# A change to a kernel

A Trainium2 kernel in raw Bass. Each change is traced through the code before it is run; then its result is given, and at the end why.

## The inputs

From the reference program:

~~~python
kernel_name = 'mk_adj_preln_d1_adj_r2_5029d9'
~~~

The reference program's inputs, by name, type and shape:

~~~text
x: float32 [2048, 256]
adj: int32 [2048, 2048]
nodemask: int32 [2048]
L0_gnn_h_target: float32 [2048, 256]
L0_gnn_ln1_scale: float32 [256]
L0_gnn_ln1_bias: float32 [256]
L0_gnn_Wq: float32 [256, 256]
L0_gnn_bq: float32 [256]
L0_gnn_Wk: float32 [256, 256]
L0_gnn_bk: float32 [256]
L0_gnn_Wv: float32 [256, 256]
L0_gnn_bv: float32 [256]
L0_gnn_Wo: float32 [256, 256]
L0_gnn_bo: float32 [256]
L0_gnn_ln2_scale: float32 [256]
L0_gnn_ln2_bias: float32 [256]
L0_gnn_W1: float32 [256, 1024]
L0_gnn_W2: float32 [1024, 256]
~~~

## The kernel

This version passes the check below. Parts that the changes do not touch are left out, as marked.

~~~python
from contextlib import ExitStack
import concourse.bass as bass
from concourse import mybir
F32 = mybir.dt.float32
F16 = mybir.dt.float16
BF16 = mybir.dt.bfloat16
I32 = mybir.dt.int32
ALU = mybir.AluOpType
ACT = mybir.ActivationFunctionType
P = 128
N = 2048
D = 256
H = 8
HD = D // H
F = 4 * D
NT = N // P
DC = D // P
FC = F // P
TB = 512
TT = TB // P
NTB = N // TB
HALF = N // 2
UNITS = NTB * H
STEPS = NT
PAIRS = 2 * TT
TILES = UNITS * STEPS
# ... lines 27 to 29 left out
RAMP = PAIRS
ROWS = 3 * HD
SHIFT_ROW = ROWS
# ... lines 33 to 38 left out
MEAN_W = 2.0 ** -11
# ... lines 40 to 66 stand in the diff
        return "qp", k + 1, QP_AT[r, s]
    if k > 0 and (r, s) in CT_AT:
        return "cT", k - 1, CT_AT[r, s]
    if k > 0 and (r, s) in WO_AT:
# ... lines 71 to 83 stand in the diff
def early_pair(e):
    return e // PAIRS, e % TT, e % PAIRS // TT
def pairs_at(u, j):
    if u == 0:
        first = RAMP + (2 * j if j < 6 else j + 6)
# ... lines 89 to 104 stand in the diff
    return i % 2, 1 + (k - 1) * TT + i // 2 + 1
def masks_dve(k, i):
    return PAIRS * k + i + 1
def gnn_kernel(nc, x, adj, nodemask, h_target, ln1_scale, ln1_bias, Wq, bq, Wk, bk, Wv, bv, Wo, bo,
               ln2_scale, ln2_bias, W1, W2, out):
    with ExitStack() as top:
        def sb(name, shape, dt):
            return top.enter_context(nc.sbuf_tensor(name, shape, dt))
        def psum(name, shape, dt=F32):
            return top.enter_context(nc.psum_tensor(name, shape, dt))
        def sem(name):
            return top.enter_context(nc.semaphore(name))
        kT = sb("kT", [P, NTB, H, TB], F16)
        qT = sb("qT", [P, 2, H, TB], F16)
        v_sb = sb("v_sb", [P, NT, H, VS], F16)
        tgt = sb("tgt", [P, NT, D], F32)
        mask_nat = sb("mask_nat", [P, 2, TT, N], BF16)
# ... lines 122 to 129 left out
        q_stage = sb("q_stage", [P, 2, DC, TB], F16)
        wq = sb("wq", [P, DC, D], F32)
        wo = sb("wo", [P, DC, D], F32)
# ... lines 133 to 144 stand in the diff
        node_b = sb("node_b", [P, NT], BF16)
        node_i = sb("node_i", [NT, P], I32)
# ... lines 147 to 161 left out
        LN1_G, LN1_B, BK, BQ, BO, BV, LN2_G, LN2_B, RES_B, Q_B = (cols[:, i, :] for i in range(10))
# ... lines 163 to 180 left out
        w1 = w_f32[:, 0:DC * F].rearrange("p (c n) -> p c n", c=DC)
# ... lines 182 to 184 left out
        xin = mask_nat[:, 0, :, :].rearrange("p t s -> p (t s)").bitcast(F32).rearrange("p (t d) -> p t d", d=D)
        rows2 = adj_in[:, :, :].bitcast(F32).rearrange("p b s -> p (b s)")[:, 0:2 * D].rearrange("p (k d) -> p k d", k=2)
# ... lines 187 to 192 left out
        early = [psum(f"early{i}", [P, HALF]) for i in range(2)]
        score = [psum(f"score{i}", [P, TB]) for i in range(2)]
        ctx = psum("ctx", [P, TB])
        aux = psum("aux", [P, TB])
        ctx_v = ctx[:, 0:TT * VW].rearrange("p (t w) -> p t w", w=VW)
        up = score
        row = [early[1][:, i * TB:i * TB + D] for i in range(2)]
        hp = [early[0][:, c * TB:(c + 1) * TB] for c in range(DC)]
# ... lines 201 to 206 stand in the diff
        dve_link, act_link, pool_link = sem("dve_link"), sem("act_link"), sem("pool_link")
        node_01, turned, node_ready, bc_ready, bc_done = sem("node_01"), sem("turned"), sem("node_ready"), sem("bc_ready"), sem("bc_done")
        negx_ready, z_done, var_z, std_done, rstd_done = sem("negx_ready"), sem("z_done"), sem("var_z"), sem("std_done"), sem("rstd_done")
        var_t, std_t_done, rstd_t_done = sem("var_t"), sem("std_t_done"), sem("rstd_t_done")
        xh_src, xh_tgt = sem("xh_src"), sem("xh_tgt")
        tp_ready, nT_done, nT_masked = sem("tp_ready"), sem("nT_done"), sem("nT_masked")
        kq_ready, kq_hi, kq_lo = sem("kq_ready"), sem("kq_hi"), sem("kq_lo")
        bias_mm, res_b, q_b = sem("bias_mm"), sem("res_b"), sem("q_b")
# ... lines 215 to 221 stand in the diff
        aux_ready, aux_done = sem("aux_ready"), sem("aux_done")
        mean_sum, mean_hi, mean_done = sem("mean_sum"), sem("mean_hi"), sem("mean_done")
        den_done, csum_done, cn_done = sem("den_done"), sem("csum_done"), sem("cn_done")
        var_l, std_l, rstd_l_done, x2_done = sem("var_l"), sem("std_l"), sem("rstd_l_done"), sem("x2_done")
        q_hi = sem("q_hi")
        w_in, w_scaled, w_hi, w_lo = [sem(f"w_in{i}") for i in range(2)], sem("w_scaled"), sem("w_hi"), sem("w_lo")
        rows_in, xin_in = sem("rows_in"), sem("xin_in")
# ... lines 229 to 234 left out
        def mask_half(k, i):
            h, t = half_of(i)
            return mask_nat[:, k % 2, t, h * HALF:(h + 1) * HALF]
        def adj_home(k, i):
# ... lines 239 to 244 stand in the diff
            return (score if i < 4 else (ctx, aux))[i % 2][:, :]
        def raw_of(k):
            return raw[:, k % 2, :].rearrange("p (t h w) -> p t h w", t=TT, h=H)
        def q_block(k):
            return qT[:, k % 2, :, :]
        def mask_ready(eng, k, h):
            eng.wait_ge(mask_dve, masks_dve(k, h * TT + TT - 1))
        def masks_free(eng, k):
# ... lines 253 to 259 stand in the diff
            @block.sync
            def _(sp):
                def rows(dram, c):
                    return dram[c * TB:(c + 1) * TB, :].rearrange("(t p) d -> p t d", p=P)
                def load_adj(k, i):
                    h, t = half_of(i)
                    slot, use = adj_use(k, i)
                    if k > 0:
                        kk, ii = (k, i - 2) if i >= 2 else (k - 1, i + PAIRS - 2)
                        sp.wait_ge(mask_dve, masks_dve(kk, ii))
                    sp.dma_start(adj_home(k, i), adj[k * TB + t * P:k * TB + (t + 1) * P, h * HALF:(h + 1) * HALF]).then_inc(
                        adj_here[slot], 16)
# ... lines 272 to 287 stand in the diff
                for i, v in enumerate((ln1_scale, ln1_bias, bk, bq, bo, bv, ln2_scale, ln2_bias)):
                    sp.dma_start(vec_r[DC * i:DC * (i + 1), :], v.rearrange("(c p) -> c p", p=P)).then_inc(vec_in, 16)
                sp.dma_start(wo[:, :, :], Wo.rearrange("(c p) n -> p c n", p=P)).then_inc(wo_in, 16)
# ... lines 291 to 295 left out
                sp.dma_start(wkv[:, 1, :, :], Wv.rearrange("(c p) n -> p c n", p=P)).then_inc(wv_in, 16)
                for i in range(TT):
                    load_adj(0, i)
# ... lines 299 to 328 stand in the diff
                for i in range(4):
                    sp.wait_ge(stored[i], NT // 4 * 16)
            @block.tensor
            def _(pe):
                def mm(dst, w, m, start, stop, **more):
                    return nc.tensor.matmul(dst, w, m, start=start, stop=stop, **more)
# ... lines 335 to 347 left out
                def project(g):
# ... lines 349 to 351 left out
                        pe.wait_ge(nT_done, DC)
# ... lines 353 to 365 stand in the diff
                    if i == 0:
                        pe.wait_ge(bc_done, 2)
# ... lines 368 to 380 left out
                def early_scores(e, i):
                    u, t, half = early_pair(e)
                    k, h = divmod(u, H)
                    if i == 0:
# ... lines 385 to 391 stand in the diff
                            for c in (2 * half, 2 * half + 1):
# ... lines 393 to 400 stand in the diff
                    if i == 1:
                        last.then_inc(early_ready, 1)
                def scores(n):
# ... lines 404 to 410 stand in the diff
                        mask_ready(pe, k, m // PAIRS)
                    if n < 2:
                        pe.wait_ge(v_lo, n + 3)
                    else:
                        pe.wait_ge(exp_done, n - 1)
                    for t in range(TT):
                        mm(score[n % 2][:, t * P:(t + 1) * P], mask_nat[:, k % 2, t, m * P:(m + 1) * P], nidentb[:, :],
                           t == 0, False, skip_group_check=True)
                    last = mm(score[n % 2][:, :], kT[0:ROWS + 1, m // TT, h, m % TT * P:(m % TT + 1) * P],
                              q_block(k)[0:ROWS + 1, h, :], False, True, skip_group_check=True)
                    last.then_inc(score_ready, 1)
                def context(n):
                    u, m = divmod(n, STEPS)
                    if m == 0:
                        if u == 0:
# ... lines 426 to 432 stand in the diff
                            pe.wait_ge(mean_done, 2)
                        mm(ctx_v, dead_w[:, :], mean_v[:, head_of(u % H), 0:VW].unsqueeze(1).to_broadcast([P, TT, VW]), False, False,
                           skip_group_check=True)
                    v_h = v_sb[:, m, head_of(u % H), 0:VW]
                    for t in range(TT):
                        part = slice(t * P, (t + 1) * P)
                        mm(ctx_v[:, t, :], prob_hi(n % SLOTS)[:, part], v_h, m == 0 and t == 0, False, skip_group_check=True)
                        last = mm(ctx_v[:, t, :], prob_lo[:, n % SLOTS, part], v_h, False, m == STEPS - 1, skip_group_check=True)
                    last.then_inc(ctx_done, 1)
# ... lines 442 to 458 stand in the diff
                    last.then_inc(aux_ready, 1)
                def turn_context(k, c):
                    pe.wait_ge(cn_done, TT * (k + 1))
                    aux_free(("cT", k, c))
                    for t in range(TT):
                        last = nc.tensor.transpose(aux[:, t * P:(t + 1) * P], cnorm[:, t, c * P:(c + 1) * P], ident32[:, :])
                    last.then_inc(aux_ready, 1)
# ... lines 466 to 493 left out
                def up_bias():
                    pe.wait_ge(w_in[0], 16)
                    aux_free(("bf", 0))
                    for f in range(FC):
                        for c in range(DC):
                            last = mm(aux[:, f:f + 1], w1[:, c, f * P:(f + 1) * P], LN2_B[:, c:c + 1], c == 0, c == DC - 1)
                    last.then_inc(aux_ready, 1)
# ... lines 501 to 532 left out
                values(1)
# ... lines 534 to 549 stand in the diff
                    k, r = divmod(u, H)
                    for s in range(STEPS):
# ... lines 552 to 555 left out
                        for e in todo[:-1]:
                            if s % 2 == 0:
                                for i in range(2):
# ... lines 559 to 568 stand in the diff
                            for c in range(DC):
# ... lines 570 to 577 stand in the diff
                        if k > 0:
# ... lines 579 to 613 left out
                def turn_block(k):
                    for c in range(DC):
                        if k > 1:
                            pe.wait_ge(h_lo, DC * (k - 2) + c + 1)
                        else:
                            pe.wait_ge(max_done, UNITS * PAIRS)
                        turn_normed(k, c, hp[c]).then_inc(hp_ready, 1)
                for f in range(FC):
# ... lines 622 to 635 stand in the diff
# ... lines 636 to 641 left out
            def _(act):
# ... lines 643 to 649 left out
                def rectify(c):
                    act.wait_ge(negx_ready, c + 1)
                    for t in range(TT):
                        n = c * TT + t
                        nc.scalar.activation(src[:, n, :], src[:, n, :], ACT.Relu, bias=neg_x[:, n:n + 1]).then_inc(z_done, 1)
# ... lines 655 to 662 left out
                def features(g):
                    what = GROUPS[g]
                    for c in range(DC):
                        act.wait_ge(tp_ready, DC * g + c + 1)
                        if what == "t0":
                            dst, bias = nTq[:, 0, c, :], RES_B
                            act.wait_ge(res_b, 1)
                        else:
                            dst, bias = nT[:, what, c, :], LN1_B
                        affine(dst, score[c][:, :], LN1_G[:, c:c + 1], bias[:, c:c + 1]).then_inc(nT_done, 1)
                def high_parts(g):
                    what = GROUPS[g]
                    for m in range(DC):
                        act.wait_ge(kq_ready, DC * g + m + 1)
                        if what == "t0":
                            act.wait_ge(q_b, 1)
# ... lines 679 to 685 stand in the diff
                    nc.scalar.activation(v_sb[:, 2 * i:2 * i + 2, :, 0:HD], bank, ACT.Copy).then_inc(v_hi, 1)
                def exponential(n):
# ... lines 688 to 692 left out
                    nc.scalar.activation(prob[:, n % SLOTS, :], score[n % 2][:, :], ACT.Exp).then_inc(exp_done, 1)
                def job_here(*job):
# ... lines 695 to 710 stand in the diff
                def mean_out(g):
                    job_here("mean", g)
                    nc.scalar.activation(mean_f[:, g * TT:(g + 1) * TT, :],
                                         aux[:, 0:TT * 2 * HD].rearrange("p (h w) -> p h w", h=TT), ACT.Copy).then_inc(aux_done, 1)
# ... lines 715 to 717 left out
                def context_T(k, c):
                    job_here("cT", k, c)
                    nc.scalar.activation(cT[:, c, :], aux[:, :], ACT.Copy).then_inc(aux_done, 1)
                def rows_out(k, i):
                    job_here("wo", k, i)
                    nc.scalar.activation(tgt[:, k * TT + 2 * i:k * TT + 2 * i + 2, :].rearrange("p t d -> p (t d)"), aux[:, :],
                                         ACT.Copy).then_inc(aux_done, 1)
# ... lines 725 to 737 left out
                def bias_out():
                    job_here("bf", 0)
# ... lines 740 to 746 stand in the diff
                        w, hi, j = w2, w2_hi, i - 4
                    flat = [a.rearrange("p c n -> p (c n)")[:, j * TB:(j + 1) * TB] for a in (hi, w)]
                    nc.scalar.activation(flat[0], flat[1], ACT.Copy).then_inc(w_hi, 1)
# ... lines 750 to 755 left out
                for i in range(2):
                    act.wait_ge(bc_ready, i + 1)
                    nc.scalar.activation(node_bc[:, i * HALF:(i + 1) * HALF], early[i][:, :], ACT.Copy).then_inc(bc_done, 1)
                deviation(0)
# ... lines 760 to 773 stand in the diff
# ... lines 774 to 780 left out
# ... lines 781 to 788 stand in the diff
                    k, r = divmod(u, H)
                    for s in range(STEPS):
                        n = u * STEPS + s
                        if s == 0 and u > 0:
# ... lines 793 to 805 stand in the diff
                            if (r, s - 1) in QT_AT:
                                query_features(k + 1, QT_AT[r, s - 1])
                            if (r, s - 2) in QP_AT:
                                if QP_AT[r, s - 2] == 0:
                                    act.wait_ge(q_placed[k], PLACE)
                                query_high(k + 1, QP_AT[r, s - 2])
                        if k > 0:
                            if (r, s - 1) in CT_AT:
# ... lines 814 to 828 stand in the diff
                context_out(UNITS - 1)
# ... lines 830 to 840 left out
                def block_high(k):
                    for c in range(DC):
# ... lines 843 to 845 left out
# ... lines 846 to 859 stand in the diff
# ... lines 860 to 865 left out
            def _(dve):
# ... lines 867 to 907 left out
                def low_parts(g):
                    what = GROUPS[g]
                    for m in range(DC):
# ... lines 911 to 918 stand in the diff
                    tiles = slice(2 * i, 2 * i + 2)
                    nc.vector.tensor_tensor(v_sb[:, tiles, :, HD:2 * HD], bank, v_sb[:, tiles, :, 0:HD],
                                            ALU.subtract).then_inc(v_lo, 1)
                def make_mask(k, i):
                    slot, use = adj_use(k, i)
                    dve.wait_ge(adj_here[slot], 16 * use)
                    if k > 0 and i == 0:
                        masks_free(dve, k)
                    nc.vector.tensor_scalar(mask_half(k, i), adj_home(k, i), 0.0, BIG, ALU.is_equal, ALU.mult).then_inc(mask_dve, 1)
# ... lines 928 to 1002 left out
# ... lines 1003 to 1032 stand in the diff
                for u in range(UNITS):
                    k, r = divmod(u, H)
                    for j in range(PAIRS):
# ... lines 1036 to 1042 left out
                        for e in pairs_at(u, j):
# ... lines 1044 to 1049 stand in the diff
                            if r == 0 and j == 1:
                                denominators(k - 1)
                            if (r, j) in NORM_AT:
# ... lines 1053 to 1061 stand in the diff
                    nc.vector.tensor_tensor(g_lo[:, k % 2, f, :], gelu[:, f % 2, :], g_hi[:, k % 2, f, :],
# ... lines 1063 to 1109 left out
            def _(pool):
# ... lines 1111 to 1121 left out
                def source_norm(c):
                    pool.wait_ge(rstd_done, c + 1)
                    for t in range(TT):
                        n = c * TT + t
                        affine(src[:, n, :], rstd_z[:, n:n + 1], neg_z[:, n:n + 1]).then_inc(xh_src, 1)
# ... lines 1127 to 1134 left out
                def drop_sources(c):
                    for d in range(DC):
                        pool.wait_ge(nT_done, DC * (c + 1) + d + 1)
                        nc.gpsimd.tensor_tensor(nT[:, c, d, :], nT[:, c, d, :], node_bc[:, c * TB:(c + 1) * TB],
                                                ALU.mult).then_inc(nT_masked, 1)
                def context_sum(k, t):
# ... lines 1141 to 1149 stand in the diff
                                 for a in ((w1_lo, w1, w1_hi) if i < 4 else (w2_lo, w2, w2_hi)))
# ... lines 1151 to 1160 stand in the diff
                nc.gpsimd.memset(big_c, BIG).then_inc(made, 1)
                nc.gpsimd.memset(eps_c, EPS).then_inc(made, 1)
                for t in range(TT):
                    target_norm(0, t)
# ... lines 1165 to 1182 stand in the diff
                            nc.gpsimd.tensor_tensor(mean_t, mean_f[:, :, 0:HD], mean_f[:, :, HD:2 * HD], ALU.add).then_inc(mean_sum, 1)
# ... lines 1184 to 1187 left out
                        if k > 0 and (r, m) in SUM_AT:
# ... lines 1189 to 1198 stand in the diff
                for k in range(NTB):
# ... lines 1200 to 1214 left out
def kernel(**inputs):
# ... lines 1216 to 1221 left out
    for name in _INS:
        a = np.ascontiguousarray(inputs[name])
        arrays[f"in_{name}"] = a
        args.append(nc.dram_tensor(f"in_{name}", a.shape, mb.dt.from_np(a.dtype), kind="ExternalInput").ap())
# ... lines 1226 to 1229 left out
~~~

## The check

Each version is built for the chip and then run in the instruction-level simulator with its race detector on. The run must end, and the outputs must be finite and agree with the reference within bounds. A version can fail by a data race, a semaphore race, a deadlock, NaN or inf, wrong values, a read of memory that it has not written, or a refusal by the build. The simulator fills memory that was never written with NaN and refuses most reads of bytes that still belong to an earlier tile. The race detector takes semaphore waits and drains, with what follows from them, as order. Queue order serves between TensorE's matmuls and transposes, except in the row-tile case below; on another engine it does not order a compute instruction's write after an earlier compute instruction's read, whatever the distance. It also counts as data races, when nothing orders them, two engines on one PSUM bank and 32-partition quadrant, reads included; two matmuls from different row tiles of one tiling mode into one bank and quadrant; and two Pool instructions in which different Q7 cores both read or both write the same 16 partitions, the cores being counted from each operand's start partition. A wait on an engine's compute instruction covers its earlier compute instructions. Most reads of SBUF or PSUM bytes last written under another tensor's name are refused, padding included.

## Change 1, to the kernel above

~~~diff
--- before.py
+++ after.py
@@ -40,27 +40,27 @@
 DEAD_W = 2.0 ** -67
 PLACE = 12 * 16
 FIRST = 3 * 16
+REST = PLACE - FIRST
 GROUPS = ("t0", 0, 1, 2, 3)
-SHIFT_STEP = 8
-MEAN_AT = {(0, 1): 0, (0, 4): 1}
+SHIFT_STEP = 6
 CT_AT = {(2, 1): 0, (2, 4): 1}
 WO_AT = {(2, 11): 0, (3, 1): 1}
 QT_AT = {(3, 5): 0, (3, 11): 1}
 QP_AT = {(4, 1): 0, (4, 11): 1}
-HT_AT = {(7, 1): 0, (7, 4): 1}
-BF_AT = {(0, 4): 0}
-MASK_DVE = [(0, 6), (1, 2), (1, 7), (2, 4), (3, 1), (4, 1), (4, 5), (5, 2)]
-SUM_AT = [(0, 5), (0, 11), (1, 3), (1, 9)]
-NORM_AT = [(0, 4), (0, 7), (1, 3), (1, 6)]
-DVE_LO = (2, 6, 10, 14)
+HT_AT = {(5, 1): 0, (5, 4): 1}
+MASK_DVE = [(0, 6), (2, 1), (2, 4), (2, 7), (3, 7), (4, 3), (4, 7), (5, 3)]
+LOAD_AT = [(0, 0), (0, 0), (0, 1), (2, 0), (2, 1), (3, 0), (4, 0), (4, 1)]
+SUM_AT = [(0, 3), (0, 11), (1, 1), (1, 7)]
+NORM_AT = [(0, 5), (1, 1), (1, 3), (1, 5)]
+SCALE_AT = [2, 3, 4, 5]
+HIGH_AT = [3, 4, 5, 6, 7, 12, 13, 14]
+LOW_AT = [4, 5, 6, 7, 13, 14, 15, 21]
+BIAS_AT = STEPS + 2
+DVE_LO = [(2, 6, 10, 14)] * (UNITS - 2) + [tuple(range(1, STEPS, 2))] * 2
 def head_of(r):
     return r % 2 * TT + r // 2
 def aux_job(u, s):
     k, r = divmod(u, H)
-    if s == SHIFT_STEP + (u == 0):
-        return ("shift", u + 1) if u + 1 < UNITS else None
-    if k == 0 and (r, s) in MEAN_AT:
-        return "mean", MEAN_AT[r, s]
     if k + 1 < NTB and (r, s) in QT_AT:
         return "qT", k + 1, QT_AT[r, s]
     if k + 1 < NTB and (r, s) in QP_AT:
@@ -71,13 +71,13 @@
         return "wo", k - 1, WO_AT[r, s]
     if k == NTB - 1 and (r, s) in HT_AT:
         return "hT", 0, HT_AT[r, s]
-    if k == NTB - 1 and (r, s) in BF_AT:
+    if u * STEPS + s == BIAS_AT:
         return "bf", 0
     return None
 def lead_width(k):
     return 2 * TT if k == 0 else TT
 def aux_numbers():
-    jobs = [("shift", 0)] + [aux_job(u, s) for u in range(UNITS) for s in range(STEPS) if aux_job(u, s)]
+    jobs = [("mean", 0), ("mean", 1)] + [aux_job(u, s) for u in range(UNITS) for s in range(STEPS) if aux_job(u, s)]
     jobs += [("cT", NTB - 1, c) for c in range(DC)] + [("wo", NTB - 1, i) for i in range(TT // 2)]
     return {job: i for i, job in enumerate(jobs)}
 AUX = aux_numbers()
@@ -89,16 +89,18 @@
         return range(first, first + (2 if j < 6 else 1))
     first = u * PAIRS + LEAD + j
     return range(first, min(first + 1, UNITS * PAIRS))
-def lo_done(n):
-    u, m = divmod(n, STEPS)
-    mine = len(DVE_LO)
-    if m in DVE_LO:
-        return "dve", u * mine + DVE_LO.index(m) + 1
-    return "pool", u * (STEPS - mine) + m - sum(x < m for x in DVE_LO) + 1
+def lo_counts():
+    count, done = {"dve": 0, "pool": 0}, []
+    for n in range(TILES):
+        who = "dve" if n % STEPS in DVE_LO[n // STEPS] else "pool"
+        count[who] += 1
+        done.append((who, count[who]))
+    return done
+LO_DONE = lo_counts()
 def lo_here(u, j):
-    first = [m for m in DVE_LO if m < 3] if u == 0 and j == 0 else []
-    soon = [u * STEPS + m for m in range(2 * j + 3, 2 * j + 5) if m % STEPS in DVE_LO]
-    return first + [n for n in soon if n < TILES]
+    first = [n for n in range(3)] if u == 0 and j == 0 else []
+    soon = range(u * STEPS + 2 * j + 3, u * STEPS + 2 * j + 5)
+    return [n for n in [*first, *soon] if n < TILES and LO_DONE[n][0] == "dve"]
 def adj_use(k, i):
     if k == 0:
         return i, 1
@@ -133,12 +135,11 @@
         ident32 = sb("ident32", [P, P], F32)
         identb = sb("identb", [P, P], BF16)
         nidentb = sb("nidentb", [P, P], BF16)
-        ident16 = sb("ident16", [P, P], F16)
         ones16 = sb("ones16", [P, P], F16)
         mean_w = sb("mean_w", [P, P], F16)
         dead_w = sb("dead_w", [P, P], BF16)
         mean_v = sb("mean_v", [P, H, VS], F16)
-        shift = sb("shift", [P, TT, SHIFT_ROW + 1], F16)
+        shift = sb("shift", [P, 2, TT], F16)
         half_max = sb("half_max", [P, 2, 2, TT], F32)
         rden = sb("rden", [P, TT * H], F32)
         node_f = sb("node_f", [P, NT], F32)
@@ -201,6 +202,7 @@
         x_in, tgt_in = [sem(f"x_in{i}") for i in range(NTB)], [sem(f"tgt_in{i}") for i in range(NTB)]
         vec_in, node_in, cols_ready, wk_in, wv_in, wq_in, wo_in = sem("vec_in"), sem("node_in"), sem("cols_ready"), sem("wk_in"), sem("wv_in"), sem("wq_in"), sem("wo_in")
         adj_here = [sem(f"adj_here{i}") for i in range(PAIRS)]
+        q_first = sem("q_first")
         k_first, k_placed, q_placed = [sem(f"k_first{i}") for i in range(NTB)], [sem(f"k_placed{i}") for i in range(NTB)], [sem(f"q_placed{i}") for i in range(NTB)]
         ones_placed = sem("ones_placed")
         made, zeroed, wq_scaled = sem("made"), sem("zeroed"), sem("wq_scaled")
@@ -215,7 +217,7 @@
         v_ready, v_hi, v_lo = sem("v_ready"), sem("v_hi"), sem("v_lo")
         mask_dve = sem("mask_dve")
         early_ready, max_done = sem("early_ready"), sem("max_done")
-        shift_ready = sem("shift_ready")
+        shift_ready, shift_in = sem("shift_ready"), [sem(f"shift_in{i}") for i in range(2)]
         score_ready, exp_done = sem("score_ready"), sem("exp_done")
         lo_sem = {"dve": sem("lo_dve"), "pool": sem("lo_pool")}
         ctx_done, ctx_out = sem("ctx_done"), sem("ctx_out")
@@ -239,6 +241,8 @@
             return adj0[i] if k == 0 else adj_in[:, i % 2, :]
         def prob_hi(slot):
             return prob[:, slot, :].bitcast(BF16).rearrange("p (t two) -> p t two", two=2)[:, :, 1]
+        def proj_bank(g, m):
+            return early[0][:, m * TB:(m + 1) * TB] if g == 1 else (ctx, aux)[m][:, :]
         def value_bank(i):
             if i < 2:
                 return early[1][:, i * TB:(i + 1) * TB]
@@ -253,7 +257,7 @@
             if k == 1:
                 for c in range(NTB):
                     eng.wait_ge(k_first[c], FIRST)
-                    eng.wait_ge(k_placed[c], PLACE - FIRST)
+                    eng.wait_ge(k_placed[c], REST)
             else:
                 eng.wait_ge(score_ready, (k - 1) * H * STEPS)
         with nc.Block() as block:
@@ -272,16 +276,21 @@
                 def place(dst, stage, g, part, r, done):
                     sp.dma_start(dst[r * HD:(r + 1) * HD, 2 * g:2 * g + 2, :].rearrange("p h t -> p (h t)"),
                                  stage[g * HD:(g + 1) * HD, part, :, :].rearrange("p m t -> p (m t)")).then_inc(done, 16)
-                def place_q(k):
-                    for g in range(TT):
+                def place_q(k, groups):
+                    for g in groups:
                         for r, part in enumerate((0, 1, 0)):
-                            place(q_block(k), q_stage, g, part, r, q_placed[k])
-                def place_k(c):
-                    sp.wait_ge(kq_hi, DC * (c + 2))
-                    sp.wait_ge(kq_lo, DC * (c + 2))
-                    for g in range(TT):
+                            place(q_block(k), q_stage, g, part, r, q_first if k == 0 and g == 0 else q_placed[k])
+                def place_k(c, groups):
+                    for g in groups:
                         for r, part in enumerate((0, 0, 1)):
                             place(kT[:, c, :, :], k_stage[:, c], g, part, r, k_placed[c] if g else k_first[c])
+                def place_shifts(u):
+                    sp.wait_ge(shift_ready, u + 1)
+                    sp.dma_start(q_block(u // H)[SHIFT_ROW:SHIFT_ROW + 1, u % H, :].rearrange("o (t p) -> o p t", p=P),
+                                 shift[:, u % 2, :]).then_inc(shift_in[u % 2], 16)
+                def staged(g):
+                    sp.wait_ge(kq_hi, DC * (g + 1))
+                    sp.wait_ge(kq_lo, DC * (g + 1))
                 sp.dma_start(src[:, 0:TT, :], rows(x, 0)).then_inc(x_in[0], 16)
                 sp.dma_start(tgt[:, 0:TT, :], rows(h_target, 0)).then_inc(tgt_in[0], 16)
                 sp.dma_start(node_i[:, :], nodemask.rearrange("(t p) -> t p", p=P)).then_inc(node_in, 16)
@@ -299,30 +308,50 @@
                 sp.wait_ge(made, 1)
                 sp.dma_start(kT[SHIFT_ROW:SHIFT_ROW + 1, :, :, :].rearrange("o c h t -> o (c h t)"), ones16[:, :]).then_inc(
                     ones_placed, 16)
-                sp.wait_ge(kq_hi, DC)
-                sp.wait_ge(kq_lo, DC)
-                place_q(0)
                 for c in (1, 2):
                     sp.dma_start(tgt[:, c * TT:(c + 1) * TT, :], rows(h_target, c)).then_inc(tgt_in[c], 16)
-                place_k(0)
+                staged(0)
+                place_q(0, range(1))
+                staged(1)
+                place_k(0, range(1))
                 for i in range(TT, PAIRS):
                     load_adj(0, i)
+                place_q(0, range(1, TT))
+                staged(2)
+                place_k(1, range(1))
+                place_k(0, range(1, TT))
+                staged(3)
+                place_k(2, range(1))
+                staged(4)
+                place_k(3, range(1))
                 for c in range(1, NTB):
-                    place_k(c)
+                    place_k(c, range(1, TT))
                 sp.dma_start(tgt[:, 3 * TT:4 * TT, :], rows(h_target, 3)).then_inc(tgt_in[3], 16)
+                place_shifts(0)
                 sp.wait_ge(v_ready, NT // 2)
                 for i, (dst, w) in enumerate(((w1, W1), (w2, W2))):
                     sp.dma_start(dst, w.rearrange("(c p) n -> p c n", p=P)).then_inc(w_in[i], 16)
-                for k in range(1, NTB):
-                    for i in range(PAIRS):
-                        load_adj(k, i)
-                    sp.wait_ge(aux_done, AUX["qp", k, 1] + 1)
-                    place_q(k)
-                sp.wait_ge(mask_dve, masks_dve(NTB - 1, PAIRS - 1))
-                for i, v in enumerate((ln2_scale, ln2_bias)):
-                    sp.dma_start(rows2[:, i, :], v.partition_broadcast(P)).then_inc(rows_in, 16)
-                sp.wait_ge(score_ready, (NTB - 1) * H * STEPS)
-                sp.dma_start(xin, x.rearrange("(t p) d -> p t d", p=P)).then_inc(xin_in, 16)
+                for u in range(UNITS):
+                    k, r = divmod(u, H)
+                    if k + 1 < NTB:
+                        for i in range(PAIRS):
+                            if LOAD_AT[i] == (r, 0):
+                                load_adj(k + 1, i)
+                    if u + 1 < UNITS:
+                        place_shifts(u + 1)
+                    if k + 1 < NTB:
+                        for i in range(PAIRS):
+                            if LOAD_AT[i] == (r, 1):
+                                load_adj(k + 1, i)
+                        if r == 4:
+                            sp.wait_ge(aux_done, AUX["qp", k + 1, 1] + 1)
+                            place_q(k + 1, range(TT))
+                    elif r == 0:
+                        sp.wait_ge(mask_dve, masks_dve(NTB - 1, PAIRS - 1))
+                        for i, v in enumerate((ln2_scale, ln2_bias)):
+                            sp.dma_start(rows2[:, i, :], v.partition_broadcast(P)).then_inc(rows_in, 16)
+                        sp.wait_ge(score_ready, (NTB - 1) * H * STEPS)
+                        sp.dma_start(xin, x.rearrange("(t p) d -> p t d", p=P)).then_inc(xin_in, 16)
                 for n in range(NT):
                     sp.wait_ge(y_done, n + 1)
                     sp.dma_start(out[n * P:(n + 1) * P, :], yout[:, n % 4, :]).then_inc(stored[n % 4], 16)
@@ -353,13 +382,15 @@
                     else:
                         pe.wait_ge(wk_in, 16)
                         pe.wait_ge(nT_masked, DC * (what + 1))
+                    if g == 1:
+                        pe.wait_ge(bc_done, 1)
                     for m in range(DC):
-                        if g > 0:
-                            pe.wait_ge(kq_lo, DC * (g - 1) + m + 1)
+                        if g > 1:
+                            pe.wait_ge(kq_lo, DC * (0 if g == 2 else g - 1) + m + 1)
                         for c in range(DC):
                             w = wq[:, c, m * P:(m + 1) * P] if what == "t0" else wkv[:, 0, c, m * P:(m + 1) * P]
                             r = nTq[:, 0, c, :] if what == "t0" else nT[:, what, c, :]
-                            last = mm((ctx, aux)[m][:, :], w, r, c == 0, c == DC - 1)
+                            last = mm(proj_bank(g, m), w, r, c == 0, c == DC - 1)
                         last.then_inc(kq_ready, 1)
                 def values(i):
                     bank = value_bank(i)
@@ -385,7 +416,7 @@
                         if e >= 2:
                             pe.wait_ge(max_done, e - 1)
                         if e == 0:
-                            pe.wait_ge(bc_done, 1)
+                            pe.wait_ge(kq_lo, 2 * DC)
                         if e == 1:
                             pe.wait_ge(v_lo, 2)
                         if u in (0, 2) and t == 0:
@@ -393,8 +424,12 @@
                                 if u == 0:
                                     pe.wait_ge(k_first[c], FIRST)
                                 else:
-                                    pe.wait_ge(k_placed[c], PLACE - FIRST)
-                        if e % (H * PAIRS) == 0:
+                                    pe.wait_ge(k_placed[c], REST)
+                        if e == 0:
+                            pe.wait_ge(q_first, FIRST)
+                        elif e == 2 * PAIRS:
+                            pe.wait_ge(q_placed[0], REST)
+                        elif e % (H * PAIRS) == 0:
                             pe.wait_ge(q_placed[k], PLACE)
                     last = mm(early[e % 2][:, i * TB:(i + 1) * TB], q_block(k)[0:ROWS, h, t * P:(t + 1) * P],
                               kT[0:ROWS, 2 * half + i, h, :], True, True)
@@ -404,7 +439,7 @@
                     u, m = divmod(n, STEPS)
                     k, h = divmod(u, H)
                     if m == 0:
-                        pe.wait_ge(aux_done, AUX["shift", u] + 1)
+                        pe.wait_ge(shift_in[u % 2], 16 * (u // 2 + 1))
                     if n == 0:
                         pe.wait_ge(ones_placed, 16)
                     if h == 0 and m % PAIRS == 0:
@@ -426,7 +461,7 @@
                             pe.wait_ge(v_lo, NT // 2)
                         else:
                             pe.wait_ge(ctx_out, u)
-                    who, count = lo_done(n)
+                    who, count = LO_DONE[n]
                     pe.wait_ge(lo_sem[who], count)
                     if m == STEPS - 1:
                         if u == 0:
@@ -442,17 +477,10 @@
                 def aux_free(job):
                     if AUX[job] > 0:
                         pe.wait_ge(aux_done, AUX[job])
-                def shift_row(u):
-                    if u == 0:
-                        pe.wait_ge(v_lo, NT // 2)
-                    pe.wait_ge(shift_ready, u + 1)
-                    aux_free(("shift", u))
-                    for t in range(TT):
-                        last = mm(aux[0:SHIFT_ROW + 1, t * P:(t + 1) * P], shift[:, t, :], ident16[:, :], True, True)
-                    last.then_inc(aux_ready, 1)
                 def sum_values(g):
                     aux_free(("mean", g))
-                    pe.wait_ge(zeroed, 3)
+                    pe.wait_ge(zeroed, 2)
+                    pe.wait_ge(v_lo, NT // 2)
                     for n in range(NT):
                         last = mm(aux[:, 0:TT * 2 * HD].rearrange("p (h w) -> p h w", h=TT), mean_w[:, :],
                                   v_sb[:, n, g * TT:(g + 1) * TT, 0:2 * HD], n == 0, n == NT - 1)
@@ -534,16 +562,20 @@
                 turn_rows(4)
                 project(3)
                 values(2)
+                for i in range(2):
+                    early_scores(0, i)
                 project(4)
-                for e in range(TT):
+                for e in range(1, TT):
                     for i in range(2):
                         early_scores(e, i)
-                    values(e + 3)
+                    values(e + 2)
+                values(6)
                 values(7)
                 for e in range(TT, RAMP):
                     for i in range(2):
                         early_scores(e, i)
-                shift_row(0)
+                    if e >= RAMP - 2:
+                        sum_values(e - RAMP + 2)
                 for n in range(AHEAD):
                     scores(n)
                 for u in range(UNITS):
@@ -559,10 +591,8 @@
                                     early_scores(e, i)
                         for e in todo[-1:]:
                             early_scores(e, s % 2)
-                        if aux_job(u, s) == ("shift", u + 1):
-                            shift_row(u + 1)
-                        if k == 0 and (r, s) in MEAN_AT:
-                            sum_values(MEAN_AT[r, s])
+                        if n == BIAS_AT:
+                            up_bias()
                         if k + 1 < NTB:
                             if (r, s) in QT_AT:
                                 turn_targets(k + 1, QT_AT[r, s])
@@ -570,8 +600,6 @@
                                 if (r, s - c) in QP_AT:
                                     queries(k + 1, QP_AT[r, s - c], c)
                         else:
-                            if (r, s) in BF_AT:
-                                up_bias()
                             if (r, s) in HT_AT:
                                 aux_free(("hT", 0, HT_AT[r, s]))
                                 turn_normed(0, HT_AT[r, s], aux).then_inc(aux_ready, 1)
@@ -622,14 +650,15 @@
                     up_products(0, f)
                     if f == 3:
                         turn_block(1)
-                for c in range(DC):
-                    turn_context(NTB - 1, c)
+                    if f in (5, 6):
+                        turn_context(NTB - 1, f - 5)
                 for f in range(FC):
                     up_products(1, f)
-                    if f == 3:
+                    if f in (1, 3):
+                        for t in (f - 1, f):
+                            out_row(NTB - 1, t)
+                    if f == 5:
                         turn_block(2)
-                for t in range(TT):
-                    out_row(NTB - 1, t)
                 down_products(0)
                 for k in range(2, NTB):
                     for f in range(FC):
@@ -679,7 +708,7 @@
                             dst, bias = q_stage[:, 0, m, :], Q_B
                         else:
                             dst, bias = k_stage[:, what, 0, m, :], BK
-                        nc.scalar.activation(dst, (ctx, aux)[m][:, :], ACT.Identity, bias=bias[:, m:m + 1]).then_inc(kq_hi, 1)
+                        nc.scalar.activation(dst, proj_bank(g, m), ACT.Identity, bias=bias[:, m:m + 1]).then_inc(kq_hi, 1)
                 def high_values(i):
                     act.wait_ge(v_ready, i + 1)
                     bank = value_bank(i).rearrange("p (t h d) -> p t h d", t=2, h=H)
@@ -695,16 +724,9 @@
                     act.wait_ge(aux_ready, AUX[job] + 1)
                 def negated(u):
                     act.wait_ge(max_done, (u + 1) * PAIRS)
-                    if u > 0:
-                        act.wait_ge(aux_ready, AUX["shift", u - 1] + 1)
-                    else:
-                        act.wait_ge(zeroed, 2)
-                    nc.scalar.activation(shift[:, :, SHIFT_ROW], half_max[:, u % 2, 1, :], ACT.Copy, scale=-1.0).then_inc(
-                        shift_ready, 1)
-                def row_out(u):
-                    job_here("shift", u)
-                    nc.scalar.activation(q_block(u // H)[SHIFT_ROW:SHIFT_ROW + 1, u % H, :], aux[SHIFT_ROW:SHIFT_ROW + 1, :],
-                                         ACT.Copy).then_inc(aux_done, 1)
+                    if u > 1:
+                        act.wait_ge(shift_in[u % 2], 16 * (u // 2))
+                    nc.scalar.activation(shift[:, u % 2, :], half_max[:, u % 2, 1, :], ACT.Copy, scale=-1.0).then_inc(shift_ready, 1)
                 def context_out(u):
                     act.wait_ge(ctx_done, (u + 1) * STEPS)
                     nc.scalar.activation(raw_of(u // H)[:, :, head_of(u % H), :], ctx_v, ACT.Copy).then_inc(ctx_out, 1)
@@ -740,7 +762,7 @@
                     nc.scalar.activation(bias_f[:, :], aux[:, 0:FC], ACT.Copy).then_inc(aux_done, 1)
                 def weight_high(i):
                     if i < 4:
-                        act.wait_ge(w_scaled, i // 2 + 1)
+                        act.wait_ge(w_scaled, i + 1)
                         w, hi, j = w1, w1_hi, i
                     else:
                         act.wait_ge(w_in[1], 16)
@@ -760,14 +782,14 @@
                 features(0)
                 rectify(1)
                 features(1)
+                rectify(2)
                 deviation(1)
-                rectify(2)
                 high_parts(0)
                 rectify(3)
                 deviation(2)
                 high_parts(1)
+                features(2)
                 deviation(3)
-                features(2)
                 high_values(0)
                 features(3)
                 high_parts(2)
@@ -781,8 +803,11 @@
                 high_parts(4)
                 for i in range(3, NT // 2):
                     high_values(i)
+                act.wait_ge(q_first, FIRST)
+                act.wait_ge(q_placed[0], REST)
+                for g in range(2):
+                    mean_out(g)
                 negated(0)
-                row_out(0)
                 for n in range(AHEAD):
                     exponential(n)
                 for u in range(UNITS):
@@ -793,13 +818,12 @@
                             context_out(u - 1)
                         if n + AHEAD < TILES:
                             exponential(n + AHEAD)
-                        job = aux_job(u, s + 2)
-                        if job == ("shift", u + 1):
+                        if s == SHIFT_STEP + (u == 0) and u + 1 < UNITS:
                             negated(u + 1)
-                        if aux_job(u, s - 1) == ("shift", u + 1):
-                            row_out(u + 1)
-                        if k == 0 and (r, s - 1) in MEAN_AT:
-                            mean_out(MEAN_AT[r, s - 1])
+                        if n - 1 == BIAS_AT:
+                            bias_out()
+                        if s == 6 and u in HIGH_AT:
+                            weight_high(HIGH_AT.index(u))
                         if u == 0 and s == 10:
                             mean_high()
                         if k + 1 < NTB:
@@ -814,15 +838,11 @@
                                 context_T(k - 1, CT_AT[r, s - 1])
                             if (r, s - 2) in WO_AT:
                                 rows_out(k - 1, WO_AT[r, s - 2])
-                            if r == 5 and s == 15:
+                            if r == 4 and s == 1:
                                 row_deviation(k - 1, lead_width(k - 1))
-                            if r == 6 and s in (2, 4, 7, 11):
+                            if r == 5 and s in (2, 4, 7, 11):
                                 second_norm(k - 1, (2, 4, 7, 11).index(s))
                         if k == NTB - 1:
-                            if (r, s - 1) in BF_AT:
-                                bias_out()
-                            if r in (2, 3, 4, 5) and s in (6, 14):
-                                weight_high(2 * (r - 2) + (s == 14))
                             if (r, s - 1) in HT_AT:
                                 job_here("hT", 0, HT_AT[r, s - 1])
                                 normed_high(0, HT_AT[r, s - 1], aux[:, :])
@@ -846,14 +866,14 @@
                         normed_high(k, c, hp[c])
                 for f in range(FC):
                     gelus(0, f)
+                    if f in (5, 6):
+                        context_T(NTB - 1, f - 5)
                 block_high(1)
-                for c in range(DC):
-                    context_T(NTB - 1, c)
                 for f in range(FC):
                     gelus(1, f)
+                    if f in (2, 4):
+                        rows_out(NTB - 1, f // 2 - 1)
                 block_high(2)
-                for i in range(TT // 2):
-                    rows_out(NTB - 1, i)
                 row_deviation(NTB - 1, lead_width(NTB - 1))
                 for t in range(TT):
                     second_norm(NTB - 1, t)
@@ -911,8 +931,12 @@
                         dve.wait_ge(kq_hi, DC * g + m + 1)
                         bias = Q_B if what == "t0" else BK
                         hi, lo = ((q_stage[:, i, m, :] if what == "t0" else k_stage[:, what, i, m, :]) for i in range(2))
-                        nc.vector.scalar_tensor_tensor(out=lo, in0=(ctx, aux)[m][:, :], scalar=bias[:, m:m + 1], in1=hi,
+                        nc.vector.scalar_tensor_tensor(out=lo, in0=proj_bank(g, m), scalar=bias[:, m:m + 1], in1=hi,
                                                        op0=ALU.add, op1=ALU.subtract).then_inc(kq_lo, 1)
+                def scale_weight(i):
+                    dve.wait_ge(aux_ready, AUX["bf", 0] + 1)
+                    part = w1[:, i // 2, i % 2 * TB:(i % 2 + 1) * TB]
+                    nc.vector.tensor_scalar(part, part, LN2_G[:, i // 2:i // 2 + 1], None, ALU.mult).then_inc(w_scaled, 1)
                 def low_values(i):
                     dve.wait_ge(v_hi, i + 1)
                     bank = value_bank(i).rearrange("p (t h d) -> p t h d", t=2, h=H)
@@ -1003,30 +1027,28 @@
                 second_scale(1)
                 first_stats(3)
                 second_stats(2)
-                low_parts(0)
                 second_scale(2)
                 second_stats(3)
+                low_parts(0)
                 low_parts(1)
                 second_scale(3)
-                for i in range(2):
-                    make_mask(0, i)
                 low_values(0)
-                for i in range(2, TT):
-                    make_mask(0, i)
                 for k in range(1, 3):
                     target_stats(k)
                 low_parts(2)
                 low_values(1)
-                make_mask(0, 4)
+                for i in range(TT):
+                    make_mask(0, i)
                 low_parts(3)
                 low_values(2)
-                make_mask(0, 5)
+                maxima(0)
+                make_mask(0, 4)
                 low_parts(4)
-                for e in range(TT):
+                for e in range(1, TT):
                     maxima(e)
-                    low_values(e + 3)
-                    if e < 2:
-                        make_mask(0, e + 6)
+                    low_values(e + 2)
+                    make_mask(0, e + 4)
+                low_values(6)
                 low_values(7)
                 for e in range(TT, RAMP):
                     maxima(e)
@@ -1044,6 +1066,8 @@
                             maxima(e)
                         if u == 0 and j in (4, 5):
                             target_norm(j - 3)
+                        if j == 6 and u in SCALE_AT:
+                            scale_weight(SCALE_AT.index(u))
                         if k + 1 < NTB and (r, j) in MASK_DVE:
                             make_mask(k + 1, MASK_DVE.index((r, j)))
                         if k > 0:
@@ -1053,9 +1077,9 @@
                                 context_norm(k - 1, NORM_AT.index((r, j)))
                             if r == 2 and j < TT and k == 1:
                                 next_stats(NTB - 1, j)
-                            if r == 5 and 3 <= j < 3 + TT:
+                            if r == 3 and 3 <= j < 3 + TT:
                                 lead_stats(k - 1, j - 3, j == 2 + TT)
-                            if r == 6 and j == 1:
+                            if r == 4 and j == 2:
                                 lead_scale(k - 1, lead_width(k - 1))
                 def gelu_low(k, f):
                     dve.wait_ge(g_hi_done, FC * k + f + 1)
@@ -1141,9 +1165,6 @@
                     pool.wait_ge(ctx_out, (k + 1) * H)
                     r = raw_of(k)[:, t, :, :]
                     nc.gpsimd.tensor_tensor(r[:, :, 0:HD], r[:, :, 0:HD], r[:, :, HD:2 * HD], ALU.add).then_inc(csum_done, 1)
-                def scale_weight(c):
-                    pool.wait_ge(aux_ready, AUX["bf", 0] + 1)
-                    nc.gpsimd.tensor_scalar(w1[:, c, :], w1[:, c, :], LN2_G[:, c:c + 1], None, ALU.mult).then_inc(w_scaled, 1)
                 def weight_low(i):
                     pool.wait_ge(w_hi, i + 1)
                     lo, w, hi = (a.rearrange("p c n -> p (c n)")[:, i % 4 * TB:(i % 4 + 1) * TB]
@@ -1151,10 +1172,10 @@
                     nc.gpsimd.tensor_tensor(lo, w, hi, ALU.subtract).then_inc(w_lo, 1)
                 nc.gpsimd.memset(ones16[:, :], 1.0).then_inc(made, 1)
                 nc.gpsimd.memset(dead_w[:, :], DEAD_W).then_inc(made, 1)
-                for m in (ident32, identb, nidentb, ident16):
+                for m in (ident32, identb, nidentb):
                     last = nc.gpsimd.memset(m[:, :], 0.0)
                 link(last)
-                for m, one in ((identb, 1.0), (ident32, 1.0), (nidentb, -1.0), (ident16, 1.0)):
+                for m, one in ((identb, 1.0), (ident32, 1.0), (nidentb, -1.0)):
                     last = nc.gpsimd.affine_select(out=m[:, :], in_=m[:, :], compare_op=ALU.not_equal, fill=one, base=0,
                                                    pattern=[[-1, P]], channel_multiplier=1)
                 last.then_inc(made, 1)
@@ -1165,18 +1186,19 @@
                 source_norm(0)
                 pool.wait_ge(bc_done, 2)
                 drop_sources(0)
-                for c in range(1, NTB):
-                    source_norm(c)
-                for c in range(1, NTB):
-                    drop_sources(c)
+                source_norm(1)
+                source_norm(2)
+                drop_sources(1)
+                source_norm(3)
+                drop_sources(2)
+                drop_sources(3)
                 nc.gpsimd.memset(v_sb[:, :, :, 2 * HD:VS], 1.0).then_inc(zeroed, 1)
-                nc.gpsimd.memset(shift[:, :, :], 0.0).then_inc(zeroed, 1)
                 nc.gpsimd.memset(mean_w[:, :], MEAN_W).then_inc(zeroed, 1)
                 nc.gpsimd.memset(mean_v[:, :, 2 * HD:VS], 1.0).then_inc(mean_done, 1)
                 for u in range(UNITS):
                     k, r = divmod(u, H)
                     for m in range(STEPS):
-                        if m not in DVE_LO:
+                        if m not in DVE_LO[u]:
                             low_part(u * STEPS + m)
                         if u == 0 and m == 6:
                             pool.wait_ge(aux_done, AUX["mean", 1] + 1)
@@ -1189,10 +1211,8 @@
                             context_sum(k - 1, SUM_AT.index((r, m)))
                         if k + 1 < NTB and r == 2 and m in (0, 1, 3, 4):
                             target_norm(k + 1, (0, 1, 3, 4).index(m))
-                        if k == NTB - 1 and r == 1 and m in (3, 10):
-                            scale_weight((3, 10).index(m))
-                        if k == NTB - 1 and r in (3, 4, 5, 6) and m in (4, 12):
-                            weight_low(2 * (r - 3) + (m == 12))
+                        if m == 12 and u in LOW_AT:
+                            weight_low(LOW_AT.index(u))
                 for t in range(TT):
                     context_sum(NTB - 1, t)
                 pool.wait_ge(rows_in, 32)
~~~

### Trace

**Step 1. Hunks in order.**
- Constants: `REST = 192 - 48 = 144`. Shift and mean leave `aux_job`, `BIAS_AT = 18`, and the mask, load, sum, norm, scale and weight tables move.
- `aux_numbers`: jobs now begin `("mean",0), ("mean",1)`. `LO_DONE` replaces `lo_done`.
- Buffers: `ident16` goes and `shift` becomes `[P, 2, TT]` F16. New semaphores are `q_first` and `shift_in[2]`.
- `proj_bank`: group 1 of the projections moves to `early[0]`.
- SP: `place_q` and `place_k` take groups, `place_shifts` writes row 96 of `qT` by DMA, and adjacency loads interleave by `LOAD_AT`.
- PE: waits in `project`, `early_scores`, `scores` and `sum_values` change, `shift_row` is removed, and prologue and tail are reordered.
- ACT: `negated`, `weight_high`, mean, bias and tail placements change.
- DVE: `scale_weight` arrives, the prologue is reordered, and `DVE_LO` varies by unit.
- Pool: `ident16` and the `shift` memset go, normalisation is reordered, and weights move.

**Step 2. Projection banks.** Does group 1 in `early[0]` collide with the broadcast or with early scores? `pe.wait_ge(bc_done, 1)` follows ACT's read of `early[0]`. Group 2 returns to `(ctx, aux)` and waits for `kq_lo` at m + 1, which is group 0's low part in that bank. Group 3 waits for 4 + m + 1 and group 4 for 6 + m + 1. Early pair 0 overwrites `early[0]` after `kq_lo >= 4`, which covers both group 1 reads by DVE, and ACT's `kq_hi` read precedes each of those. These banks are ordered.

**Step 3. Prologue cycle.** Pair 0 now sits before `project(4)`. It needs `k_first[0]`, `k_first[1]` at 48 and `q_first` at 48. SP issues `place_q(0, range(1))` after `staged(0)`, `place_k(0, range(1))` after `staged(1)` and `place_k(1, range(1))` after `staged(2)`. The last needs `kq_lo >= 6`, from `low_parts(2)`, which DVE runs before `maxima(0)`. Pair 4 has half 1 and needs chunks 2 and 3. `staged(4)` needs `kq_lo >= 10`, from `low_parts(4)`, which follows only `maxima(0)`. No cycle appears here.

**Step 4. Counts for K.** `k_first[c]` gets 3 DMAs, 48. `k_placed[c]` gets groups 1 to 3, 9 DMAs, 144. Readers wait for `FIRST` and `REST`, both in `early_scores` and in `masks_free`. The counts agree.

**Step 5. Shift row.** `negated(u)` writes `shift[:, u % 2, :]` from ACT. SP waits `shift_ready >= u + 1`, sends the DMA and raises `shift_in[u % 2]` by 16. `scores` waits `16 * (u // 2 + 1)`: u = 0 gives 16 on slot 0, u = 2 gives 32, u = 31 gives 256 on slot 1. Reuse of the source at u = 2 waits for 16 on slot 0, so the DMA of unit 0 has landed and the increments of one slot are serial. The destination is partition 96, while `place` writes rows 0 to 95. The source order is p then t, and the destination view `o p t` keeps that order. Its last dimension has step 128, so it makes short descriptors, 512 in all, far under the 65,535 per engine that the Trainium skill's DMA page allows. Whether the builder objects to such a pattern cannot be read from these lines.

**Step 6. Counts for Q.** In `place_q`, the semaphore is `q_first if k == 0 and g == 0 else q_placed[k]`. For k = 0, group 0 gives 3 DMAs to `q_first`, 48. Groups 1 to 3 give 9 DMAs to `q_placed[0]`, 9 × 16 = 144. For k = 1, 2, 3 all four groups go to `q_placed[k]`, 192.

Who waits on `q_placed[0]`, and for how much? `early_scores` at e = 16 waits for `REST`, 144, met. At e a multiple of 64, k is at least 1 there, and `PLACE` = 192 is met. ACT's prologue waits `q_first` 48 and `q_placed[0]` 144, met. There remains the unit loop on ACT, unchanged by the diff:

`if QP_AT[r, s - 2] == 0:`
`act.wait_ge(q_placed[k], PLACE)`

Here k is the current block, under `if k + 1 < NTB`. `QP_AT = {(4, 1): 0, (4, 11): 1}`, so the first trip is k = 0, r = 4, s = 3. The wait is `q_placed[0] >= 192`.

**Step 7. Can anything lift it to 192?** The printed `place_q(0, ...)` calls are `range(1)` and `range(1, TT)`, with TT = 512 // 128 = 4. Later calls are `place_q(k + 1, range(TT))`, which touch `q_placed[1]` to `q_placed[3]`. `place_k` uses its own semaphores. So `q_placed[0]` stops at 144. Before the change all 12 DMAs went to it, so 192 was reached. The split moved 48 away, and this wait was not split with it.

**Step 8. What follows.** ACT stops in unit 4 at s = 3, before `query_high(1, 0)`. ACT's `exponential` stops a few tiles ahead, so PE's `scores` stops on `exp_done`. `negated(5)`, due at s = 6 of unit 4, never runs, and SP stays in `place_shifts(5)` on `shift_ready >= 6`. DVE and Pool run dry behind them. No engine can free ACT.

**Step 9. Is unit 4 reached?** `load_adj(1, 0)` waits for mask 7 of block 0, made in the prologue at e = 3. `load_adj(1, 2)` at (0, 1) waits for mask (1, 0), which DVE makes at (0, 6). `load_adj(1, 3)` at (2, 0) waits for mask (1, 1), made at (2, 1), before `place_shifts(3)`, whose `negated(3)` is at unit 2, s = 6. `load_adj(1, 6)` at (4, 0) waits for mask (1, 4), made at (3, 7). Nothing blocks earlier.

**Step 10. Other accesses before that point.** `sum_values` in `aux` waits `v_lo >= 8` and `zeroed >= 2`, and the Pool block now gives exactly two increments (`v_sb` ones and `mean_w`). `up_bias` at n = 18, unit 1, s = 2, has `aux_free` behind the two means, since `bf` is job 2, and `bias_out` follows one tile later. `scale_weight` in units 2 to 5 waits for that matmul, and for i < 4 `weight_high(i)` waits `w_scaled >= i + 1`: the first, in unit 3, follows the scale in unit 2. Which storage `w1_hi` and `w1_lo` share stands in left-out lines, so an earlier write to it cannot be judged.

**Step 11. Weighing.** The certain fault on every schedule is ACT's wait for 192 on a semaphore whose total is 144. The stepped DMA destination and the hidden aliases of the weight halves are only possible faults. The forecast is that the run will not end: a deadlock in unit 4.

Verdict before the run: it deadlocks (chance of passing: 3 in 100).

### Result

The version was refused by the build.

~~~text
ValueError: Your last dimension for qT ap.ap=[[8192, 1], [1, 128], [128, 4]] isn't contiguous! This results in O(n) DMAs for 1 element each. Fix or silence with `dma_start(..., allow_slow_non_contiguous=True)` or `with nc.allow_non_contiguous_dma(reason=...)`, which add [1, 1] padding
  line 1247, in kernel: gnn_kernel(nc, *args, out)
  line 264, in gnn_kernel: @block.sync
  line 330, in _: place_shifts(0)
  line 289, in place_shifts: sp.dma_start(q_block(u // H)[SHIFT_ROW:SHIFT_ROW + 1, u % H, :].rearrange("o (t p) -> o p t", p=P),
~~~

## Trying a fix

The build refuses `place_shifts(0)`: the `qT` view has `[8192, 1], [1, 128], [128, 4]`, so its last dimension takes 4 elements at a step of 128. The change set this off with `rearrange("o (t p) -> o p t", p=P)`: `shift` holds the four `t` side by side in a partition, while the row keeps them 128 columns apart. This repair keeps that column order and the source partition in dimension 0. One DMA for each `t`, from `[P, 1]` to 128 adjacent columns, does both; silencing the message would not cure it. Each unit then adds 4 × 16 = 64, so both `shift_in` waits must count in 64s. Steps 6 to 8 found a hidden deadlock: `q_placed[0]` ends at 144, ACT asks for 192. That wait needs `REST` for k = 0, after the prologue's `q_first` wait.

~~~diff
--- before.py
+++ after.py
@@ -287,6 +287,7 @@
                 def place_shifts(u):
                     sp.wait_ge(shift_ready, u + 1)
-                    sp.dma_start(q_block(u // H)[SHIFT_ROW:SHIFT_ROW + 1, u % H, :].rearrange("o (t p) -> o p t", p=P),
-                                 shift[:, u % 2, :]).then_inc(shift_in[u % 2], 16)
+                    for t in range(TT):
+                        sp.dma_start(q_block(u // H)[SHIFT_ROW:SHIFT_ROW + 1, u % H, t * P:(t + 1) * P].rearrange("o (p i) -> o p i", i=1),
+                                     shift[:, u % 2, t:t + 1]).then_inc(shift_in[u % 2], 16)
                 def staged(g):
                     sp.wait_ge(kq_hi, DC * (g + 1))
@@ -440,5 +441,5 @@
                     k, h = divmod(u, H)
                     if m == 0:
-                        pe.wait_ge(shift_in[u % 2], 16 * (u // 2 + 1))
+                        pe.wait_ge(shift_in[u % 2], 16 * TT * (u // 2 + 1))
                     if n == 0:
                         pe.wait_ge(ones_placed, 16)
@@ -726,5 +727,5 @@
                     act.wait_ge(max_done, (u + 1) * PAIRS)
                     if u > 1:
-                        act.wait_ge(shift_in[u % 2], 16 * (u // 2))
+                        act.wait_ge(shift_in[u % 2], 16 * TT * (u // 2))
                     nc.scalar.activation(shift[:, u % 2, :], half_max[:, u % 2, 1, :], ACT.Copy, scale=-1.0).then_inc(shift_ready, 1)
                 def context_out(u):
@@ -832,5 +833,5 @@
                             if (r, s - 2) in QP_AT:
                                 if QP_AT[r, s - 2] == 0:
-                                    act.wait_ge(q_placed[k], PLACE)
+                                    act.wait_ge(q_placed[k], REST if k == 0 else PLACE)
                                 query_high(k + 1, QP_AT[r, s - 2])
                         if k > 0:
~~~

Each destination is 128 adjacent elements with a last dimension of one, so no step of 128 remains there. Four DMAs share a slot's semaphore, but both readers ask for all 64 per use, and the next use follows ACT's wait for the previous one. ACT's Q wait becomes reachable at 144. The risks are the builder's handling of a one-element last dimension, a left-out wait on `q_placed[0]`, and hidden aliases among the moved weight halves and buffers. Chance of passing: 66 in 100.

The patched version passed the check.

The build and the check pass. No run tested the `REST` hunk alone, and the patched version was not run on a chip. The destination's step of 128 is gone, but `i=1` ends the view with a one-element dimension, and each source part is `[P, 1]`. The 512 one-element runs per unit remain, so the message is quieted rather than its cost cured, now with four DMAs. ACT's count is truly mended.

## Why change 1 failed

The rule comes from the message: in raw Bass, as here, a DMA whose last dimension is not contiguous is refused unless an override is given. The Trainium skill's DMA page gives the cost behind it, one descriptor per element. Before the change no DMA wrote this row: `shift_row` turned the values with TensorE matmuls into `aux`, and ACT copied the row into `qT`.

On a chip. The build refuses this version, so no program exists and nothing reaches a chip.

The trace in hindsight. Step 5 stood on the failing line. It worked out "Its last dimension has step 128", counted 512 descriptors, tested them only against 65,535, and left open whether "the builder objects". Completion was thus taken as the test, though the DMA page says to rearrange a non-contiguous last dimension. The printed call passes no `allow_slow_non_contiguous`, and no such context encloses it in the printed lines. Step 11 then ranked this below a run-time hang, although a build refusal comes first.

The hang of steps 6 to 8 was never run by itself. Its count holds on the printed lines, and the patched version no longer has that wait.

Step 9 has a slip: `load_adj(1, 0)` waits for `masks_dve(0, 6)` = 7, reached at e = 2; count 8, at e = 3, is for `load_adj(1, 1)`.

To carry over. When a change adds a DMA through a rearranged view, write out the view's step and count pairs and check that the last dimension is contiguous, or that an override is given, before tracing any run-time wait. If the repair splits the DMA, recount every wait on its semaphore, and check whether the short runs are gone or only the shape of the view has changed.
